# A change to a kernel

A Trainium2 kernel in raw Bass. Each change is traced through the code before it is run; then its result is given, and at the end why.

## The inputs

The reference program's inputs, by name, type and shape:

~~~text
x: float32 [1, 2048, 256]
ctx_1024: float32 [1, 1601, 256]
_lenS2: int32 [1]
L0_xattn_ln_g: float32 [256]
L0_xattn_ln_b: float32 [256]
L0_xattn_Wq: float32 [256, 1024]
L0_xattn_bq: float32 [1024]
L0_xattn_Wk: float32 [256, 1024]
L0_xattn_bk: float32 [1024]
L0_xattn_Wv: float32 [256, 1024]
L0_xattn_bv: float32 [1024]
L0_xattn_Wo: float32 [1024, 256]
L0_xattn_bo: float32 [256]
L0_ffn_gate_w: float32 [8, 256]
L0_ffn_w1: float32 [8, 512, 256]
L0_ffn_w2: float32 [8, 256, 512]
L0_ffn_w3: float32 [8, 512, 256]
~~~

## The kernel

This version passes the check below. Parts that the changes do not touch are left out, as marked.

~~~python
from contextlib import ExitStack
import concourse.bass as bass
from concourse import mybir
P = 128
F32 = mybir.dt.float32
BF16 = mybir.dt.bfloat16
I32 = mybir.dt.int32
U32 = mybir.dt.uint32
ALU = mybir.AluOpType
ACT = mybir.ActivationFunctionType
AX_X = mybir.AxisListType.X
S, D, H, HD = 2048, 256, 16, 64
L = 1601
E, FF = 8, 512
EPS = 1e-5
DT = D // P
KT = -(-L // P)
LP = KT * P
ST = S // P
PAIRS = H // 2
QC = 512
CH = S // QC
QT = QC // P
VW = 2 * HD + 1
BLOCKS = 2 * CH
LAG = 2
PRING = 4
QK_UNITS = 8
FT = FF // P
# ... lines 30 to 35 stand in the diff
    def __init__(self, kt):
        self.kt = kt
        self.gsize = [2] * (kt // 2) + [1] * (kt % 2)
        self.groups = len(self.gsize)
        self.pool_groups = (1, self.groups // 2 + 1)
# ... lines 41 to 52 left out
        self.block_parts = QT * len(self.parts)
        order = [m % self.groups for m in range(-2, self.groups - 2)]
# ... lines 55 to 61 left out
    def parts_of(self, s):
        i, m = divmod(s, self.groups)
        ahead, at = (2, m - self.groups + 2) if m >= self.groups - 2 else (1, m + 2)
        return [(i + ahead, n // len(self.parts), n % len(self.parts)) for n in self.parts_at[at]]
    def part_banks(self, qt, h):
        n = len(self.parts[h])
        first = (len(self.parts) * qt + h) % self.part_slots * n
        return range(first, first + n)
# ... lines 70 to 79 left out
    def unit_block(self, u):
        kind, c = divmod(u, 4)
        n = (QC, self.kc)[kind]
        return kind, slice(c * n, (c + 1) * n), n
def for_key_count(engine, length, program):
    count = engine.value_load(length)
    def choose(plans):
# ... lines 87 to 89 left out
        with engine.If(count <= plans[0] * P):
# ... lines 91 to 94 left out
def need(eng, sem, index, per, count, least=0):
    if isinstance(index, int):
        if per * index + count > 0:
            eng.wait_ge(sem, per * index + count)
    else:
        assert per * least + count > 0
        eng.wait_ge(sem, index * per + count)
def hi_half(ap):
# ... lines 103 to 110 stand in the diff
        def maker(stack):
            def sb(name, shape, dt=F32):
                return stack.enter_context(nc.sbuf_tensor(name, shape, dt))
            def pb(name, shape, dt=F32):
                return stack.enter_context(nc.psum_tensor(name, shape, dt))
            return sb, pb
# ... lines 117 to 123 stand in the diff
        wo_lo = sb("wo_lo", [P, H * HD // P, D], BF16)
        bob = sb("bob", [P, D])
        ident = cst[:, 0:P]
        rank8 = cst[:, P + KT:P + KT + 8]
        with ExitStack() as upto_attend:
            sb, _ = maker(upto_attend)
            XH = sb("XH", [P, DT, S], BF16)
            XL = sb("XL", [P, DT, S], BF16)
            CHI = sb("CHI", [P, DT, LP], BF16)
            CLO = sb("CLO", [P, DT, LP], BF16)
            ropeq = sb("ropeq", [P, 2, S])
            ropek = sb("ropek", [P, 2, LP])
            invalid = sb("invalid", [P, LP], BF16)
            validc = sb("validc", [P, KT])
# ... lines 138 to 141 left out
            wo32 = sb("wo32", [P, H * HD // P, D])
# ... lines 143 to 146 left out
def prepare(nc, sem, maker, have):
    x, ctx_in, length, g, b = (have[k] for k in ("x", "ctx_in", "length", "g", "b"))
    rope, keypos, consts, cst = (have[k] for k in ("rope", "keypos", "consts", "cst"))
    zeros = have["zeros"]
    wo, bo, w_pairs, b_pairs, bv_cols, wo32, bob = (have[k] for k in (
        "wo", "bo", "w_pairs", "b_pairs", "bv_cols", "wo32", "bob"))
    w32, w_hi, w_lo, bqk, w_loaded, w_hi_made, w_lo_made = (have[k] for k in (
        "w32", "w_hi", "w_lo", "bqk", "w_loaded", "w_hi_made", "w_lo_made"))
    XH, XL, CHI, CLO, ropeq, ropek, invalid, validc, ident_b, eps_col, ident = (have[k] for k in (
        "XH", "XL", "CHI", "CLO", "ropeq", "ropek", "invalid", "validc", "ident_b", "eps_col", "ident"))
    NT = KT + ST
    with ExitStack() as ctx:
        sb, pb = maker(ctx)
        Z = sb("Z", [P, NT, D])
        keyb = sb("keyb", [P, LP])
        valid = sb("valid", [P, LP])
        len_i = sb("len_i", [P, 1], I32)
# ... lines 164 to 167 left out
        rounds = [(0, KT), (KT, NT)]
# ... lines 169 to 180 left out
        bo_b = sb("bo_b", [P, D])
# ... lines 182 to 207 left out
        turns = [(CHI, CLO, d, t, min(4, KT - t), 0) for t in range(0, KT, 4) for d in range(DT)]
        turns += [(XH, XL, d, t, min(4, ST - t), KT) for t in range(0, ST, 4) for d in range(DT)]
        C_TURNS = sum(at == 0 for *_, at in turns)
        with nc.Block() as block:
            @block.sync
            def _(sp):
# ... lines 214 to 216 left out
                sp.dma_start(Z[0:L - full, KT - 1, :], ctx_in[0, full:L, :]).then_inc(ctx_loaded, 16)
                sp.dma_start(Z[:, KT:NT, :], x[0].rearrange("(t p) d -> p t d", p=P)).then_inc(x_loaded, 16)
# ... lines 219 to 225 left out
            def _(act):
                act.dma_start(cst[:], consts).then_inc(small_loaded, 16)
# ... lines 228 to 232 left out
                def root(r):
                    act.wait_ge(moments, r + 1)
                    gs = [n for n, group in enumerate(groups) if group[0] == r]
                    act.activation(std[:, gs[0]:gs[-1] + 1, :], mv[:, gs[0]:gs[-1] + 1, :, 1], ACT.Sqrt, scale=(1.0, 1.0 + EPS)[r],
                                   bias=(eps_col, eps2_col)[r][:]).then_inc(std_made, 1)
                def scale(n):
                    hi, lo, d, t, k, at = turns[n]
# ... lines 240 to 243 left out
                def high(n):
                    hi, lo, d, t, k, at = turns[n]
# ... lines 246 to 268 left out
            def _(dve):
                dve.memset(Z[:, KT - 1, :], 0.0).then_inc(tail_clear, 1)
                dve.memset(mv[:], 1.0).then_inc(len_made, 1)
                dve.memset(eps2_col[:], EPS * EPS)
                dve.memset(eps_col[:], EPS).then_inc(consts_made, 1)
# ... lines 274 to 290 left out
                def normalise(r):
                    for n, (rr, t, z) in enumerate(groups):
                        if rr == r:
                            for j in range(t, z):
                                ins = dve.tensor_scalar(Z[:, j, :], Z[:, j, :], mv[:, n, j - t, 0:1], rstd[:, n, j - t:j - t + 1],
                                                        ALU.subtract, ALU.mult)
                            ins.then_inc(x_normed, 1)
                def scale(n):
                    hi, lo, d, t, k, at = turns[n]
# ... lines 300 to 302 left out
                    dve.scalar_tensor_tensor(out=T32[:, n % NS, 0:k * P], in0=tp[n % NB][:, 0:k, :].rearrange("p k c -> p (k c)"),
                                             scalar=gb[:, 0, d:d + 1], in1=b_valid[:, d, t * P:(t + k) * P],
                                             op0=ALU.mult, op1=ALU.add).then_inc(scaled, 1)
                def low(n):
                    hi, lo, d, t, k, at = turns[n]
# ... lines 308 to 313 left out
                dve.tensor_copy(ident_b[:], ident)
                dve.tensor_copy(len_f[:], len_i[:]).then_inc(len_made, 1)
                dve.wait_ge(len_made, 2)
                dve.tensor_scalar(validc[:], cst[:, P:P + KT], len_f[:, 0:1], None, ALU.is_lt).then_inc(valid_cols, 1)
                reciprocals(0)
                dve.wait_ge(valid_cols, 1)
                by_key = rstd[:, 0:C_GROUPS, :].rearrange("p n t -> p (n t)")[:, 0:KT]
                dve.tensor_tensor(by_key, by_key, validc[:], ALU.mult).then_inc(valid_cols, 1)
                dve.wait_ge(valid_cols, 2)
                gs = slice(0, C_GROUPS)
                dve.scalar_tensor_tensor(out=shift[:], in0=mv[:, gs, :, 0], scalar=-1.0, in1=rstd[:, gs, :],
                                         op0=ALU.mult, op1=ALU.mult).then_inc(shift_made, 1)
# ... lines 326 to 339 left out
                for c in range(2):
                    dve.tensor_tensor(ropek[:, c, :], ropeq[:, c, 0:LP], valid[:], ALU.mult)
# ... lines 342 to 345 left out
                dve.tensor_tensor(bob[:], bias_bank[:, 0:D], bo_b[:], ALU.add)
            @block.gpsimd
            def _(pool):
                pool.memset(zeros[:], 0.0)
# ... lines 350 to 354 left out
            def _(pe):
                pe.wait_ge(small_loaded, 32)
                for n, (hi, lo, d, t, k, at) in enumerate(turns):
                    if at == 0:
# ... lines 359 to 363 left out
                    for j in range(k):
                        ins = pe.transpose(tp[n % NB][:, j, :], Z[:, at + t + j, d * P:(d + 1) * P], ident)
# ... lines 366 to 368 left out
                for j in range(J):
                    ins = pe.matmul(bias_bank[:, 0:D], bv[:, j:j + 1].to_broadcast([P, P]), wo32[:, j, :],
                                    start=j == 0, stop=j == J - 1)
                ins.then_inc(bias_ready, 1)
def attend(nc, sem, maker, have):
    XH, XL, CHI, CLO, ropeq, ropek, invalid, validc, ident_b = (have[k] for k in (
        "XH", "XL", "CHI", "CLO", "ropeq", "ropek", "invalid", "validc", "ident_b"))
    w_pairs, b_pairs, o_dram = (have[k] for k in ("w_pairs", "b_pairs", "o_dram"))
    w32, w_hi, w_lo, bqk, w_loaded, w_hi_made, w_lo_made = (have[k] for k in (
# ... lines 378 to 384 stand in the diff
        Q2 = [sb(f"Q2_{a}", [HD + 1, S], BF16) for a in range(2)]
        K1 = [sb(f"K1_{a}", [P, LP], BF16) for a in range(2)]
        K2 = [sb(f"K2_{a}", [HD + 1, LP], BF16) for a in range(2)]
        VV = [sb(f"VV_{a}", [P, KT, VW], BF16) for a in range(2)]
        next_hi = [sb("next_q_hi", [P, S], BF16), sb("next_k_hi", [P, LP], BF16)]
        next_lo = [sb("next_q_lo", [P, S], BF16), sb("next_k_lo", [P, LP], BF16)]
        next_v = sb("next_v", [P, 2, KT, VW], BF16)
        q32 = sb("q32", [P, 4, QC])
        q32s = sb("q32s", [P, 4, QC])
        by_cos = sb("by_cos", [P, 2, QC])
        by_sin = sb("by_sin", [P, QC])
        turned_raw = sb("turned_raw", [P, QC])
        turned = sb("turned", [P, 2, QC])
        key0 = sb("key0", [P, 1])
        prob = sb("prob", [P, PRING, 2, QC])
        prob_lo = sb("prob_lo", [P, PRING, 2, QC], BF16)
        part_max = sb("part_max", [P, 2, QT, 3])
        max_col = sb("max_col", [P, QT], BF16)
        o_raw = sb("o_raw", [P, 2, QT, HD + 1])
        rden = sb("rden", [P, 2, QT])
        o_out = sb("o_out", [P, 2, QT, HD])
        sc = [pb(f"sc{i}", [P, QC]) for i in range(2)]
# ... lines 407 to 433 left out
        def set_of(block_):
            return block_ // CH % 2, block_ % CH
        def body(program, loop_engine):
            for p in range(PAIRS):
                program(p, p == PAIRS - 1)
        with nc.Block() as block:
            @block.tensor
            def _(pe):
                def program(pl):
                    def project(pair, u, least=0):
# ... lines 444 to 451 left out
                        if u < QK_UNITS:
                            kind, cols, n = pl.unit_block(u)
                            hi, lo = ((XH, XL), (CHI, CLO))[kind]
                            steps = [(w, z, d) for d in range(DT) for w, z in ((w_hi, hi), (w_hi, lo), (w_lo, hi))]
                            for j, (w, z, d) in enumerate(steps):
                                ins = pe.matmul(pj[:, 0:n], w[:, kind, d, :], z[:, d, cols], start=j == 0, stop=j == len(steps) - 1)
# ... lines 458 to 464 left out
                    def scores(p, s):
                        i, m = divmod(s, pl.groups)
                        a, c = set_of(i)
                        q = slice(c * QC, (c + 1) * QC)
# ... lines 469 to 516 left out
                    def slot(p, s, last):
# ... lines 518 to 535 left out
                    pe.sem_inc(pv_done, PRING)
# ... lines 537 to 549 left out
            def _(act):
                def program(pl):
                    def load_weights(pair, least=0):
                        need(act, w_lo_made, pair, 1, 0, least)
                        act.dma_start(w32[:], w_pairs[bass.ds(pair, 1)].rearrange("a p k c n -> p (a k) c n")).then_inc(w_loaded, 16)
                        need(act, cos_done, pair, QK_UNITS, 0, least)
                        act.dma_start(bqk[:], b_pairs[bass.ds(pair, 1)].rearrange("a p k -> p (a k)")).then_inc(w_loaded, 16)
# ... lines 557 to 560 left out
                    def evacuate(pair, u, least=0):
                        kind, cols, n = pl.unit_block(u)
                        need(act, pj_ready, pair, pl.units, u + 1, least)
                        need(act, swapped[u % 4], pair, 64 * 2, 64 * (u // 4), least)
                        act.activation(q32[:, u % 4, 0:n], pj[:, 0:n], ACT.Identity,
                                       bias=bqk[:, kind:kind + 1]).then_inc(pj_read_act, 1)
                    def qk_hi(pair, u, least=0):
                        kind, cols, n = pl.unit_block(u)
# ... lines 569 to 572 left out
                        act.activation(next_hi[kind][:, cols], turned[:, u % 2, 0:n], ACT.Copy).then_inc(qk_hi_made, 1)
# ... lines 574 to 600 left out
                    def max_row(p, b_):
                        a, c = set_of(b_)
                        need(act, row_ready, p, BLOCKS, b_ + 1)
                        act.activation(Q2[a][HD:HD + 1, c * QC:(c + 1) * QC], mx[0:1, 0, :], ACT.Copy, scale=-1.0).then_inc(row_made, 1)
                    def slot(p, s, last):
# ... lines 606 to 623 left out
                    act.sem_inc(exp_done, 2)
                    act.sem_inc(o_copied, 2)
# ... lines 626 to 638 left out
            def _(dve):
                def program(pl):
                    def cosines(pair, u, least=0):
                        kind, cols, n = pl.unit_block(u)
                        need(dve, pj_read_act, pair, QK_UNITS, u + 1, least)
                        dve.sem_inc(cos_seen, 1)
                        need(dve, turn_done, pair, QK_UNITS, u - 1, least)
                        dve.scalar_tensor_tensor(out=by_cos[:, u % 2, 0:n], in0=pj[:, 0:n], scalar=bqk[:, kind:kind + 1],
                                                 in1=(ropeq, ropek)[kind][:, 0, cols], op0=ALU.add, op1=ALU.mult).then_inc(cos_done, 1)
                    def first_key(pair, least=0):
# ... lines 649 to 651 left out
                        dve.tensor_tensor(key0[:], by_cos[:, 0, 0:1], by_sin[:, 0:1], ALU.add).then_inc(key0_made, 1)
                    def turn(pair, u, least=0):
                        kind, cols, n = pl.unit_block(u)
                        if kind == 0:
# ... lines 656 to 658 left out
                            dve.tensor_tensor(turned[:, u % 2, 0:n], by_cos[:, u % 2, 0:n], by_sin[:, 0:n], ALU.add).then_inc(turn_done, 1)
# ... lines 660 to 663 left out
                        dve.scalar_tensor_tensor(out=turned[:, u % 2, 0:n], in0=invalid[:, cols], scalar=key0[:, 0:1],
                                                 in1=turned_raw[:, 0:n], op0=ALU.mult, op1=ALU.add).then_inc(turn_done, 1)
                    def v_lo(pair, v, least=0):
                        ts = pl.v_tiles(v)
                        need(dve, v_hi_made, pair, pl.v_units, v + 1, least)
                        for a in range(2):
                            ins = dve.tensor_tensor(next_v[:, a, ts[0]:ts[-1] + 1, 0:HD],
# ... lines 671 to 689 left out
                    def slot(p, s, last):
# ... lines 691 to 715 left out
                    dve.sem_inc(part_read, pl.part_slots)
# ... lines 717 to 738 left out
            def _(pool):
                def program(pl):
# ... lines 741 to 743 left out
                    def sines(pair, u, least=0):
                        kind, cols, n = pl.unit_block(u)
                        need(pool, swapped[u % 4], pair, 64 * 2, 64 * (u // 4 + 1), least)
                        need(pool, turn_done, pair, QK_UNITS, u, least)
                        pool.tensor_tensor(by_sin[:, 0:n], q32s[:, u % 4, 0:n], (ropeq, ropek)[kind][:, 1, cols], ALU.mult).then_inc(sin_done, 1)
                    def sums(pair, u, least=0):
                        kind, cols, n = pl.unit_block(u)
                        need(pool, sin_done, pair, QK_UNITS, u + 1, least)
                        pool.sem_inc(sum_seen, 1)
                        need(pool, cos_done, pair, QK_UNITS, u + 1, least)
                        pool.tensor_tensor(turned_raw[:, 0:n], by_cos[:, u % 2, 0:n], by_sin[:, 0:n], ALU.add).then_inc(sum_made, 1)
                    def qk_lo(pair, u, least=0):
                        kind, cols, n = pl.unit_block(u)
                        need(pool, qk_hi_made, pair, QK_UNITS, u + 1, least)
                        pool.tensor_tensor(next_lo[kind][:, cols], turned[:, u % 2, 0:n], next_hi[kind][:, cols],
# ... lines 759 to 771 left out
                    def output(p, i):
                        need(pool, rden_made, p, BLOCKS, i + 1)
                        need(pool, o_stored[i % 2], p, 16 * BLOCKS // 2, 16 * (i // 2 + 1))
                        pool.tensor_tensor(o_out[:, i % 2, :, :], o_raw[:, i % 2, :, 0:HD], rden[:, i % 2, :].unsqueeze(2).to_broadcast([P, QT, HD]),
                                           ALU.mult).then_inc(o_made, 1)
                    def slot(p, s, last):
# ... lines 778 to 782 left out
                    def pair(p, last):
                        for s in range(LAG, BLOCKS * pl.groups + LAG):
                            slot(p, s, last)
# ... lines 786 to 791 left out
                    pool.sem_inc(o_made, 2)
# ... lines 793 to 802 left out
                    for s in range(LAG):
                        slot(0, s, False)
# ... lines 805 to 807 left out
            def _(sp):
                def program(pl):
                    def swap(pair, u, least=0):
                        kind, cols, n = pl.unit_block(u)
# ... lines 812 to 827 left out
                        sp.dma_start(K1[a][HD:P, 0:n], next_lo[1][r, 0:n]).then_inc(k_loaded[a], 16)
                        sp.dma_start(K2[a][0:HD, 0:n], next_hi[1][r, 0:n]).then_inc(k_loaded[a], 16)
                    def load_v(pair, a):
                        need(sp, v_lo_made, pair, pl.v_units, pl.v_units, 0 if isinstance(pair, int) else 1)
                        sp.dma_start(VV[a][:, 0:pl.kt, :], next_v[:, a, 0:pl.kt, :]).then_inc(v_loaded[a], 16)
# ... lines 833 to 841 stand in the diff
                        rows = o_dram[c * QC:(c + 1) * QC, :].rearrange("(t p) d -> p t d", p=P)
                        sp.dma_start(rows[:, :, bass.ds(p * P + a * HD, HD)], o_out[:, i % 2, :, :]).then_inc(o_stored[i % 2], 16)
                    def pair(p, last):
                        for s in range(LAG, BLOCKS * pl.groups + LAG):
                            if s % pl.groups == 1 and s > pl.groups:
                                store(p, s // pl.groups - 1)
# ... lines 848 to 864 left out
                    for i in range(2):
                        sp.sem_inc(o_stored[i], 16)
# ... lines 867 to 873 left out
                    body(pair, sp)
                    for i in range(2):
                        sp.wait_ge(o_stored[i], 16 + 16 * PAIRS * BLOCKS // 2)
                for_key_count(sp, length, program)
# ... lines 878 to 897 stand in the diff
    J = H * HD // P
    with ExitStack() as ctx:
        sb, pb = maker(ctx)
        o_in = sb("o_in", [P, 2, J * P])
# ... lines 902 to 908 left out
        normed = sb("normed2", [P, 2, D])
# ... lines 910 to 917 left out
        x_in_loaded = [sem(f"x_in_loaded{c}") for c in range(CH)]
# ... lines 919 to 930 left out
        with nc.Block() as block:
            @block.sync
            def _(sp):
                for t in range(ST):
                    if t >= 2:
                        sp.wait_ge(ot_ready, t - 1)
                    sp.dma_start(o_in[:, t % 2, :], o_dram[t * P:(t + 1) * P, :]).then_inc(o_loaded[t % 2], 16)
            @block.scalar
            def _(act):
                def load_x(c):
                    act.dma_start(x1[:, c * QT:(c + 1) * QT, :],
                                  x[0, c * QC:(c + 1) * QC, :].rearrange("(t p) d -> p t d", p=P)).then_inc(x_in_loaded[c], 16)
                load_x(0)
                act.dma_start(gate_sb[:], gate).then_inc(gate_loaded, 16)
# ... lines 945 to 948 left out
                for step in range(STEPS):
# ... lines 950 to 956 left out
                    if 0 <= t < ST:
                        act.wait_ge(mv_made, t + 1)
                        act.activation(std[:, t % 2:t % 2 + 1], mv[:, t % 2, 1:2], ACT.Sqrt, bias=eps_col[:]).then_inc(sd_made, 1)
                    t = step - 4
                    if 0 <= t < ST:
# ... lines 962 to 965 left out
                        act.activation(yrows[:, t, 0:D], normed[:, t % 2, :], ACT.Copy).then_inc(y_hi_made, 1)
# ... lines 967 to 974 left out
                    if step % QT == 0 and step // QT + 1 < CH:
                        load_x(step // QT + 1)
            @block.gpsimd
            def _(pool):
                for step in range(STEPS):
# ... lines 980 to 982 left out
                        pool.tensor_tensor(half(we_lo, n), we32[:, n % WS, :], half(we_hi, n), ALU.subtract).then_inc(we_lo_made, 1)
                    t = step - 4
                    if 0 <= t < ST:
                        pool.wait_ge(y_hi_made, t + 1)
# ... lines 987 to 992 stand in the diff
                        if t % QT == 0:
                            dve.wait_ge(x_in_loaded[t // QT], 16)
                        dve.tensor_tensor(x1[:, t, :], x1[:, t, :], bob[:], ALU.add).then_inc(bias_added, 1)
                        dve.wait_ge(bias_added, t + 1)
                        dve.wait_ge(wp_ready, t + 1)
                        dve.tensor_tensor(x1[:, t, :], wp[t % 2][:, 0:D], x1[:, t, :], ALU.add).then_inc(x1_made, 1)
                        dve.wait_ge(x1_made, t + 1)
                        dve.bn_stats(stats[:, t % 2, :], x1[:, t, :]).then_inc(st_made, 1)
# ... lines 1001 to 1008 left out
                    if 0 <= t < ST:
# ... lines 1010 to 1015 left out
                        dve.tensor_scalar(normed[:, t % 2, :], x1[:, t, :], mv[:, t % 2, 0:1], rstd[:, t % 2:t % 2 + 1],
                                          ALU.subtract, ALU.mult).then_inc(nm_made, 1)
                    t = step - 5
                    if 0 <= t < ST:
                        dve.wait_ge(gp_ready, t + 1)
                        dve.tensor_copy(logits[:, t, :], gp[:, 0:E]).then_inc(gp_read, 1)
            @block.tensor
            def _(pe):
                for step in range(STEPS):
                    t = step
                    if t < ST:
# ... lines 1027 to 1029 left out
                        for j in range(J):
                            ins = pe.transpose(ot[t % 2][:, j // 4, j % 4, :], o_in[:, t % 2, j * P:(j + 1) * P], ident)
                        ins.then_inc(ot_ready, 1)
                    t = step - 1
                    if 0 <= t < ST:
# ... lines 1035 to 1038 left out
                        for n, (z, w, j) in enumerate(steps):
                            ins = pe.matmul(wp[t % 2][:, 0:D], z[:, t % 2, j, :], w[:, j, :], start=n == 0, stop=n == len(steps) - 1)
                        ins.then_inc(wp_ready, 1)
                    t = step - 4
                    if 0 <= t < ST:
# ... lines 1044 to 1046 left out
                        for d in range(DT):
                            ins = pe.transpose(yt[:, d, :], normed[:, t % 2, d * P:(d + 1) * P], ident)
                        ins.then_inc(yt_ready, 1)
                    t = step - 5
                    if 0 <= t < ST:
                        pe.wait_ge(yf_made, t + 1)
                        if t == 0:
                            pe.wait_ge(gate_loaded, 16)
                        else:
                            pe.wait_ge(gp_read, t)
                        for d in range(DT):
                            ins = pe.matmul(gp[:, 0:E], YF[:, t % 2, d, :], gate_sb[:, d, :], start=d == 0, stop=d == DT - 1)
# ... lines 1059 to 1065 stand in the diff
    multiples = cst[:, at + P + E * E:at + P + E * E + ST]
    tile_numbers = cst[:, at + P + E * E + ST:at + P + E * E + ST + MT]
    W3, W2 = DT * FF, 2 * DT * FF
    TURN = 6
    TURNS = (MT - 2) // TURN - 1
    COLS = -(-MT // TURN) * TURN
    with ExitStack() as ctx:
        sb, pb = maker(ctx)
# ... lines 1074 to 1080 left out
        count = sb("count", [P, E])
# ... lines 1082 to 1086 left out
        slot = sb("slot", [P, 2, ST], U32)
# ... lines 1088 to 1090 left out
        ended = sb("ended", [1, MT, E])
        owner_f = sb("owner_f", [1, 2, MT])
        owner = sb("owner", [1, MT], I32)
        scatter_f = sb("scatter_f", [1, 2, MT])
        scatters = sb("scatters", [1, MT], I32)
# ... lines 1096 to 1109 stand in the diff
        pxt = pb("pxt", [P, 2, DT, P], BF16)
        pht = [pb(f"pht{i}", [P, 2, FT, P], BF16) for i in range(2)]
        py = [pb(f"py{i}", [P, 512]) for i in range(2)]
        pc = pb("pc", [P, 512])
        routed, picked, exp_made, chosen_made, counted, slots_made, owner_made, stores_made = (sem(n) for n in (
            "routed", "picked", "exp_made", "chosen_made", "counted", "slots_made", "owner_made", "stores_made"))
        scattered_low, scattered_high = sem("scattered_low"), sem("scattered_high")
        rows_placed = sem("rows_placed")
        load_turn = sem("load_turn")
        x_tile = [sem(f"x_tile{i}") for i in range(TURN)]
        xt_ready, xt_made = sem("xt_ready"), sem("xt_made")
        up1_ready, up3_ready = sem("up1_ready"), sem("up3_ready")
        silu_made = sem("silu_made")
        hid_made = sem("hid_made")
        hid_lo_made = sem("hid_lo_made")
        ht_ready = sem("ht_ready")
        ht_hi_made, ht_lo_made = sem("ht_hi_made"), sem("ht_lo_made")
# ... lines 1127 to 1134 stand in the diff
        def body(program, engine):
            program(0, range(1, MT), True)
        with nc.Block() as block:
            @block.sync
            def _(sp):
# ... lines 1140 to 1164 stand in the diff
                                 x1[:, c * QT:(c + 1) * QT, :]).then_inc(stored, 16)
                sp.wait_ge(stored, 16 * CH)
            @block.scalar
            def _(act):
                def silu(i, q=0):
                    need(act, up1_ready, q, TURN, i + 1)
                    need(act, hid_made, q, TURN, i)
                    act.activation(act_s[:, i % 2, :], p1[:], ACT.Silu).then_inc(silu_made, 1)
                def results(i, q=0):
                    need(act, ht_ready, q, TURN, i + 1)
# ... lines 1175 to 1181 stand in the diff
                        silu(j, q)
                        results(j - 1, q)
                act.sem_inc(y_made, 2)
                act.sem_inc(ht_hi_made, 1)
                act.wait_ge(routed, 1)
                act.activation(ew[:, 0, :], top[:, 2, :], ACT.Exp).then_inc(exp_made, 1)
                silu(0)
                body(turn, act)
# ... lines 1190 to 1220 stand in the diff
                def then(ins):
                    chain[0] += 1
                    ins.then_inc(picked, 1)
                    dve.wait_ge(picked, chain[0])
                def choose():
                    ranks = rank8.unsqueeze(1).to_broadcast([P, ST, E])
                    left = logits
                    for k in range(2):
                        def wide(row):
                            return top[:, row, :].unsqueeze(2).to_broadcast([P, ST, E])
                        then(dve.tensor_reduce(top[:, k, :], left[:], AX_X, ALU.max))
                        then(dve.tensor_tensor(g8[0][:], left[:], wide(k), ALU.is_ge))
                        then(dve.tensor_tensor(g8[1][:], g8[0][:], ranks, ALU.mult))
                        then(dve.tensor_reduce(top[:, 3, :], g8[1][:], AX_X, ALU.max))
                        then(dve.tensor_tensor(pick[k][:], g8[1][:], wide(3), ALU.is_equal))
                        if k == 0:
                            then(dve.scalar_tensor_tensor(out=g8[2][:], in0=pick[0][:], scalar=-3e38, in1=logits[:],
                                                          op0=ALU.mult, op1=ALU.add))
                            left = g8[2]
                    dve.tensor_tensor(chosen[:], pick[0][:], pick[1][:], ALU.add).then_inc(chosen_made, 1)
                    dve.tensor_tensor(top[:, 2, :], top[:, 1, :], top[:, 0, :], ALU.subtract).then_inc(routed, 1)
                def place():
                    dve.wait_ge(counted, 1)
                    then(dve.tensor_copy(count[:], py[0][:, 0:E]))
                    then(dve.tensor_tensor(filled[:], count[:].unsqueeze(2).to_broadcast([P, E, ST]),
                                           multiples.unsqueeze(1).to_broadcast([P, E, ST]), ALU.is_gt))
                    then(dve.tensor_reduce(tiles[:, 0, :], filled[:], AX_X, ALU.add))
                    then(dve.tensor_tensor(tri[:], tiles[:, 0, :].unsqueeze(1).to_broadcast([P, E, E]),
                                           experts_before.rearrange("p (a b) -> p a b", b=E), ALU.mult))
                    then(dve.tensor_reduce(tiles[:, 1, :], tri[:], AX_X, ALU.add))
                    then(dve.tensor_scalar(tiles[:, 3, :], tiles[:, 1, :], float(P), None, ALU.mult))
                    then(dve.tensor_tensor(slot_of[:], pc[:, 0:ST * E].rearrange("p (t e) -> p t e", e=E),
                                           tiles[:, 3, :].unsqueeze(1).to_broadcast([P, ST, E]), ALU.add))
                    for k in range(2):
                        then(dve.tensor_tensor(g8[k][:], slot_of[:], pick[k][:], ALU.mult))
                        then(dve.tensor_reduce(slot_f[:, k, :], g8[k][:], AX_X, ALU.add))
                    then(dve.tensor_tensor(slot_f[:, 2, :], slot_f[:, 0, :], slot_f[:, 1, :], ALU.min))
                    then(dve.tensor_tensor(slot_f[:, 3, :], slot_f[:, 0, :], slot_f[:, 1, :], ALU.max))
                    dve.tensor_copy(slot[:], slot_f[:, 2:4, :]).then_inc(slots_made, 1)
                    then(dve.tensor_tensor(tiles[:, 2, :], tiles[:, 1, :], tiles[:, 0, :], ALU.add))
                    then(dve.tensor_tensor(ended[:], tile_numbers[0:1, :].unsqueeze(2).to_broadcast([1, MT, E]),
                                           tiles[0:1, 2, :].unsqueeze(1).to_broadcast([1, MT, E]), ALU.is_ge))
                    then(dve.tensor_reduce(owner_f[:, 0, :], ended[:], AX_X, ALU.add))
                    then(dve.tensor_scalar(owner_f[:, 1, :], owner_f[:, 0, :], float(E - 1), None, ALU.min))
                    then(dve.tensor_copy(owner[:], owner_f[:, 1, :]))
                    then(dve.tensor_scalar(scatter_f[:, 0, :], tile_numbers[0:1, :], tiles[0:1, 2, 0:1], None, ALU.is_ge))
                    then(dve.tensor_scalar(scatter_f[:, 1, :], scatter_f[:, 0, :], 1.0, None, ALU.add))
                    dve.tensor_copy(scatters[:], scatter_f[:, 1, :]).then_inc(owner_made, 1)
                    for k in range(2):
# ... lines 1270 to 1276 stand in the diff
                    then(dve.tensor_scalar(ew[:, 1, :], ew[:, 0, :], 1.0, None, ALU.add))
                    then(dve.reciprocal(ew[:, 2, :], ew[:, 1, :]))
                    then(dve.tensor_tensor(ew[:, 3, :], ew[:, 0, :], ew[:, 2, :], ALU.mult))
                    then(dve.tensor_tensor(first_low[:, 0, :], slot_f[:, 0, :], slot_f[:, 1, :], ALU.is_lt))
                    then(dve.tensor_tensor(first_low[:, 1, :], slot_f[:, 0, :], slot_f[:, 1, :], ALU.is_gt))
                    for k in range(2):
                        for m in range(2):
                            then(dve.tensor_tensor(ew_part[:, 2 * k + m, :], ew[:, 2 + m, :], first_low[:, (k + m) % 2, :], ALU.mult))
                        then(dve.tensor_tensor(ew_by[:, k, :], ew_part[:, 2 * k, :], ew_part[:, 2 * k + 1, :], ALU.add))
# ... lines 1286 to 1288 left out
                def hidden(i, q=0):
                    need(dve, silu_made, q, TURN, i + 1)
                    need(dve, up3_ready, q, TURN, i + 1)
                    dve.tensor_tensor(hid[:, i % 2, :], act_s[:, i % 2, :], p3[:], ALU.mult).then_inc(hid_made, 1)
# ... lines 1293 to 1307 left out
                dve.sem_inc(hid_made, 1)
                dve.sem_inc(ht_lo_made, 1)
# ... lines 1310 to 1313 left out
                place()
                weights()
                turn_x(0)
                hidden(0)
                turn_x(1)
# ... lines 1319 to 1331 stand in the diff
            def _(pe):
                def turn_x(i, q=0):
                    need(pe, x_tile[i % TURN], q, 16, 16 * (i // TURN + 1))
                    need(pe, xt_made, q, TURN, i)
                    for h in range(2):
                        for d in range(DT):
                            ins = pe.transpose(pxt[:, h, d, :], x_in[:, i % TURN, (h * DT + d) * P:(h * DT + d + 1) * P], ident_b[:])
                    ins.then_inc(xt_ready, 1)
                def up(expert, which, i, q=0):
# ... lines 1341 to 1346 left out
                    for n, (h, w, d) in enumerate(steps):
                        at = which * W3 + d * FF
                        ins = pe.matmul((p1, p3)[which][:], xT[:, i % 2, h, d, :],
                                        w[:, bass.ds(expert, 1), at:at + FF].rearrange("p a c -> p (a c)"),
                                        start=n == 0, stop=n == len(steps) - 1)
                    ins.then_inc((up1_ready, up3_ready)[which], 1)
                def turn_hidden(i, q=0):
# ... lines 1354 to 1356 left out
                    for f in range(FT):
                        pe.transpose(pht[0][:, 0, f, :], hi_half(hid[:, i % 2, :])[:, 2 * f * P + 1:2 * (f + 1) * P:2], ident_b[:])
                    for f in range(FT):
                        ins = pe.transpose(pht[1][:, 0, f, :], hid_lo[:, i % 2, f * P:(f + 1) * P], ident_b[:])
                    ins.then_inc(ht_ready, 1)
                def down(expert, i, q=0):
                    need(pe, ht_hi_made, q, TURN, i + 1 + 1)
                    need(pe, ht_lo_made, q, TURN, i + 1 + 1)
                    need(pe, y_made, q, TURN, i + 1)
                    for f in range(FT):
                        for n, (h, w) in enumerate(((0, we_hi), (0, we_lo), (1, we_hi))):
                            at = W2 + f * D
                            ins = pe.matmul(py[i % 2][:, 0:D], hT[:, i % 2, h, f, :],
                                            w[:, bass.ds(expert, 1), at:at + D].rearrange("p a c -> p (a c)"),
                                            start=f == 0 and n == 0, stop=f == FT - 1 and n == 2)
                    ins.then_inc(down_ready, 1)
                def turn(q, tiles_, last):
                    def owner_of(j):
                        return pe.value_load(owner[0:1, bass.ds(q * TURN + j, 1)], min_val=0, max_val=E - 1)
# ... lines 1376 to 1385 left out
                pe.sem_inc(down_ready, 2)
                pe.wait_ge(chosen_made, 1)
                pe.matmul(pc[:, 0:ST * E], before_b[:], chosen[:].rearrange("p t e -> p (t e)"), start=True, stop=False)
                for t in range(ST - 1):
                    pe.matmul(pc[:, (t + 1) * E:ST * E], ones_b[:], chosen[:, t:t + 1, :].to_broadcast([P, ST - 1 - t, E]),
# ... lines 1391 to 1395 left out
                first = pe.value_load(owner[0:1, 0:1], min_val=0, max_val=E - 1)
                turn_x(0)
                up(first, 0, 0)
                up(first, 1, 0)
                turn_x(1)
                body(turn, pe)
                turn_hidden(MT - 1)
                down(pe.value_load(owner[0:1, MT - 1:MT], min_val=0, max_val=E - 1), MT - 1)
_INS = ["x", "ctx_1024", "_lenS2", "L0_xattn_ln_g", "L0_xattn_ln_b", "w_pairs", "b_pairs", "bv_cols", "L0_xattn_Wo",
        "L0_xattn_bo", "gate", "w_exp", "rope", "keypos", "consts"]
def kernel(**inputs):
# ... lines 1407 to 1410 left out
    order = np.concatenate([np.arange(0, HD, 2), np.arange(1, HD, 2)])
    cols = (np.arange(H)[:, None] * HD + order[None, :]).reshape(-1)
    def by_pair(w):
        return w.reshape(DT, P, PAIRS, P).transpose(2, 1, 0, 3)
    a["w_pairs"] = np.stack([by_pair(a["L0_xattn_Wq"][:, cols]), by_pair(a["L0_xattn_Wk"][:, cols]),
                             by_pair(a["L0_xattn_Wv"])], axis=2)
    a["b_pairs"] = np.stack([a["L0_xattn_bq"][cols].reshape(PAIRS, P), a["L0_xattn_bk"][cols].reshape(PAIRS, P)], axis=2)
    a["bv_cols"] = a["L0_xattn_bv"].reshape(PAIRS, P).T
    a["gate"] = a["L0_ffn_gate_w"].T.reshape(DT, P, E).transpose(1, 0, 2)
# ... lines 1420 to 1446 left out
~~~

## The check

Each version is built for the chip and then run in the instruction-level simulator with its race detector on. The run must end, and the outputs must be finite and agree with the reference within bounds. A version can fail by a data race, a semaphore race, a deadlock, NaN or inf, wrong values, a read of memory that it has not written, or a refusal by the build. The simulator fills memory that was never written with NaN and refuses most reads of bytes that still belong to an earlier tile.

## Change 1, to the kernel above

~~~diff
--- before.py
+++ after.py
@@ -30,6 +30,7 @@
 WC = 2 * DT * FF + FT * D
 MT = (2 * S + E * (P - 1)) // P
 KEY_TILES = (10, 11, 12, 13)
+RW = 2 * D + 2
 CLEAR_ROWS = -(-MT // (PAIRS - 1)) * P
 CLEAR_STEP = (MT * P - CLEAR_ROWS) // (PAIRS - 2)
 class Plan:
@@ -103,8 +104,8 @@
     return ap.bitcast(BF16)
 def build(nc, x, ctx_in, length, g, b, w_pairs, b_pairs, bv_cols, wo, bo, gate, w_exp, rope, keypos, consts, out):
     o_dram = nc.dram_tensor("attention_out", [S, H * HD], F32, kind="Internal").ap()
-    x_slots = nc.dram_tensor("expert_inputs", [MT * P, 2 * D], BF16, kind="Internal").ap()
-    y_slots = nc.dram_tensor("expert_outputs", [MT * P, D], F32, kind="Internal").ap()
+    x_slots = nc.dram_tensor("expert_inputs", [MT * P, RW], BF16, kind="Internal").ap()
+    y_rows = nc.dram_tensor("expert_outputs", [1 + 2 * S, D], F32, kind="Internal").ap()
     with ExitStack() as whole:
         def sem(name):
             return whole.enter_context(nc.semaphore(name))
@@ -117,7 +118,7 @@
         sb, _ = maker(whole)
         cst = sb("cst", [P, 2 * P + KT + E + E * E + ST + MT])
         zeroed = sem("slots_zeroed")
-        zeros = sb("zeros", [P, 2 * D], BF16)
+        zeros = sb("zeros", [P, RW], BF16)
         ident_b = sb("ident_b", [P, P], BF16)
         eps_col = sb("eps_col", [P, 1])
         wo_hi = sb("wo_hi", [P, H * HD // P, D], BF16)
@@ -378,7 +379,7 @@
         "w32", "w_hi", "w_lo", "bqk", "w_loaded", "w_hi_made", "w_lo_made"))
     length = have["length"].unsqueeze(0)
     wo32, wo_hi, wo_lo = (have[k] for k in ("wo32", "wo_hi", "wo_lo"))
-    x_slots, y_slots, zeros, zeroed = (have[k] for k in ("x_slots", "y_slots", "zeros", "zeroed"))
+    x_slots, zeros, zeroed = (have[k] for k in ("x_slots", "zeros", "zeroed"))
     with ExitStack() as ctx:
         sb, pb = maker(ctx)
         Q1 = [sb(f"Q1_{a}", [P, S], BF16) for a in range(2)]
@@ -833,9 +834,7 @@
                     def clear(p):
                         some = bass.ds(p * CLEAR_STEP, CLEAR_ROWS)
                         sp.dma_start(x_slots[some, :].rearrange("(t p) c -> p t c", p=P),
-                                     zeros[:].unsqueeze(1).to_broadcast([P, CLEAR_ROWS // P, 2 * D])).then_inc(zeroed, 16)
-                        sp.dma_start(y_slots[some, :].rearrange("(t p) c -> p t c", p=P),
-                                     zeros[:].bitcast(F32).unsqueeze(1).to_broadcast([P, CLEAR_ROWS // P, D])).then_inc(zeroed, 16)
+                                     zeros[:].unsqueeze(1).to_broadcast([P, CLEAR_ROWS // P, RW])).then_inc(zeroed, 16)
                     def store(p, i):
                         a, c = set_of(i)
                         need(sp, o_made, p, BLOCKS, i + 1 + 2)
@@ -878,20 +877,22 @@
 def experts(nc, sem, maker, have):
     x, gate, w_exp, o_dram, out, wo_hi, wo_lo, bob = (have[k] for k in (
         "x", "gate", "w_exp", "o_dram", "out", "wo_hi", "wo_lo", "bob"))
-    ident, ident_b, eps_col, rank8, cst, x_slots, y_slots, zeroed = (have[k] for k in (
-        "ident", "ident_b", "eps_col", "rank8", "cst", "x_slots", "y_slots", "zeroed"))
+    ident, ident_b, eps_col, rank8, cst, x_slots, y_rows, zeroed = (have[k] for k in (
+        "ident", "ident_b", "eps_col", "rank8", "cst", "x_slots", "y_rows", "zeroed"))
     with ExitStack() as both:
         sb, _ = maker(both)
         x1 = sb("x1", [P, ST, D])
-        yrows = sb("yrows", [P, ST, 2 * D], BF16)
+        yrows = sb("yrows", [P, ST, RW], BF16)
         we_hi = sb("we_hi", [P, E, WC], BF16)
         we_lo = sb("we_lo", [P, E, WC], BF16)
         logits = sb("logits", [P, ST, E])
         project_out(nc, sem, maker, locals())
         mixture(nc, sem, maker, locals())
 def project_out(nc, sem, maker, have):
-    x, gate, o_dram, ident, eps_col, x1, yrows, logits = (have[k] for k in (
-        "x", "gate", "o_dram", "ident", "eps_col", "x1", "yrows", "logits"))
+    x, gate, o_dram, ident, eps_col, x1, yrows, logits, cst = (have[k] for k in (
+        "x", "gate", "o_dram", "ident", "eps_col", "x1", "yrows", "logits", "cst"))
+    at = 2 * P + KT + E + E * E
+    first_row, partition = cst[:, at:at + ST], cst[:, P:P + 1]
     w_exp, we_hi, we_lo = (have[k] for k in ("w_exp", "we_hi", "we_lo"))
     HALF = WC // 2
     wo_hi, wo_lo, bob = (have[k] for k in ("wo_hi", "wo_lo", "bob"))
@@ -987,6 +988,8 @@
                         pool.tensor_tensor(yrows[:, t, D:2 * D], normed[:, t % 2, :], yrows[:, t, 0:D], ALU.subtract).then_inc(y_lo_made, 1)
             @block.vector
             def _(dve):
+                ids = yrows[:].rearrange("p t c -> p (t c)").bitcast(I32).rearrange("p (t c) -> p t c", c=RW // 2)
+                dve.tensor_scalar(ids[:, :, D], first_row, partition, 1.0, ALU.add, ALU.add)
                 for step in range(STEPS):
                     t = step - 2
                     if 0 <= t < ST:
@@ -1059,7 +1062,7 @@
                         ins.then_inc(gp_ready, 1)
 def mixture(nc, sem, maker, have):
     out, x1, yrows, we_hi, we_lo, logits = (have[k] for k in ("out", "x1", "yrows", "we_hi", "we_lo", "logits"))
-    cst, rank8, ident_b, x_slots, y_slots, zeroed = (have[k] for k in ("cst", "rank8", "ident_b", "x_slots", "y_slots", "zeroed"))
+    cst, rank8, ident_b, x_slots, y_rows, zeroed = (have[k] for k in ("cst", "rank8", "ident_b", "x_slots", "y_rows", "zeroed"))
     at = P + KT + E
     rows_before = cst[:, at:at + P]
     experts_before = cst[:, at + P:at + P + E * E]
@@ -1096,14 +1099,14 @@
         below_f = sb("below_f", [1, 2, COLS])
         stores_f = sb("stores_f", [1, 2, 2, TURN])
         stores = sb("stores", [1, 2, TURN], I32)
-        x_in = sb("x_in", [P, TURN, 2 * D], BF16)
+        x_in = sb("x_in", [P, TURN, RW], BF16)
         xT = sb("xT", [P, 2, 2, DT, P], BF16)
         act_s = sb("act_s", [P, 2, FF])
         hid = sb("hid", [P, 2, FF])
         hid_lo = sb("hid_lo", [P, 2, FF], BF16)
         hT = sb("hT", [P, 2, 2, FT, P], BF16)
         y_out = sb("y_out", [P, TURN, D])
-        y_low = yrows[:].rearrange("p t c -> p (t c)").bitcast(F32).rearrange("p (t d) -> p t d", d=D)
+        y_low = yrows[:].rearrange("p t c -> p (t c)").bitcast(F32)[:, 0:ST * D].rearrange("p (t d) -> p t d", d=D)
         y_high = sb("y_high", [P, ST, D])
         p1 = pb("p1", [P, FF])
         p3 = pb("p3", [P, FF])
@@ -1127,8 +1130,9 @@
         down_ready = sem("down_ready")
         y_made = sem("y_made")
         y_stored = [sem(f"y_stored{i}") for i in range(TURN)]
-        low_gathered = sem("low_gathered")
-        high_gathered = [sem(f"high_gathered{c}") for c in range(CH)]
+        high_ids_made = sem("high_ids_made")
+        low_loaded = [sem(f"low_loaded{c}") for c in range(CH)]
+        high_loaded = [sem(f"high_loaded{c}") for c in range(CH)]
         stores_seen = sem("stores_seen")
         weighted = sem("weighted")
         stored = sem("stored")
@@ -1140,25 +1144,33 @@
                 def load(i, q=0):
                     if not isinstance(q, int) or i >= TURN:
                         need(sp, xt_ready, q, TURN, i - TURN + 1)
+                        sp.wait_ge(y_stored[i % TURN], 16 * (i // TURN))
                     sp.sem_inc(load_turn, 1)
                     sp.wait_ge(rows_placed, sp.value_load(scatters[0:1, bass.ds(q * TURN + i, 1)], min_val=1, max_val=2))
                     sp.dma_start(x_in[:, i % TURN, :], x_slots[bass.ds((q * TURN + i) * P, P), :]).then_inc(x_tile[i % TURN], 16)
-                def store(i, q=0):
-                    need(sp, y_made, q, TURN, i + 1 + 2)
-                    sp.dma_start(y_slots[bass.ds((q * TURN + i) * P, P), :], y_out[:, i % TURN, :]).then_inc(y_stored[i % TURN], 16)
+                def wait_stores(k):
+                    for i in range(TURN):
+                        count = sp.value_load(stores[0:1, k, i:i + 1], min_val=16, max_val=16 * MT)
+                        sp.wait_ge(y_stored[i], count)
+                        sp.sem_inc(stores_seen, 1)
+                def load_rows(into, first, loaded):
+                    for c in range(CH):
+                        sp.dma_start(into[:, c * QT:(c + 1) * QT, :],
+                                     y_rows[first + c * QC:first + (c + 1) * QC, :].rearrange("(t p) d -> p t d", p=P)).then_inc(loaded[c], 16)
                 def turn(q, tiles_, last):
                     for j in tiles_:
                         if not last or j + TURN < tiles_.stop:
                             load(j + TURN, q)
-                        store(j - 1, q)
-                for i in range(TURN):
-                    sp.sem_inc(y_stored[i], 16)
                 sp.wait_ge(owner_made, 1)
                 sp.wait_ge(scattered_low, 16 * ST)
                 for i in range(TURN + 1):
                     load(i)
                 body(turn, sp)
-                store(MT - 1)
+                sp.wait_ge(stores_made, 1)
+                wait_stores(0)
+                load_rows(y_low, 1, low_loaded)
+                wait_stores(1)
+                load_rows(y_high, 1 + S, high_loaded)
                 for c in range(CH):
                     sp.wait_ge(weighted, ST + QT * (c + 1))
                     sp.dma_start(out[0, c * QC:(c + 1) * QC, :].rearrange("(t p) d -> p t d", p=P),
@@ -1175,7 +1187,7 @@
                     need(act, down_ready, q, TURN, i + 1)
                     act.activation(hT[:, i % 2, 0, :, :], pht[0][:, 0, :, :], ACT.Copy).then_inc(ht_hi_made, 1)
                     need(act, down_ready, q, TURN, i + 1 + 2)
-                    need(act, y_stored[i % TURN], q, 16, 16 * (i // TURN) + 16)
+                    need(act, y_stored[i % TURN], q, 16, 16 * (i // TURN))
                     act.activation(y_out[:, i % TURN, :], py[i % 2][:, 0:D], ACT.Copy).then_inc(y_made, 1)
                 def turn(q, tiles_, last):
                     for j in tiles_:
@@ -1190,31 +1202,31 @@
                 results(MT - 1)
             @block.gpsimd
             def _(pool):
-                def gather(into, k, t, done):
-                    pool.indirect_dma_start(into[:, t, :], None, y_slots,
-                                            bass.IndirectOffsetOnAxis(slot[:, k, t:t + 1], 0)).then_inc(done, 16)
-                def wait_stores(k):
-                    for i in range(TURN):
-                        count = pool.value_load(stores[0:1, k, i:i + 1], min_val=16, max_val=16 * MT)
-                        pool.wait_ge(y_stored[i], count)
-                        pool.sem_inc(stores_seen, 1)
+                def store(i):
+                    pool.wait_ge(x_tile[i % TURN], 16 * (i // TURN + 1))
+                    pool.wait_ge(y_made, i + 1 + 2)
+                    if i >= 1:
+                        pool.wait_ge(y_stored[(i - 1) % TURN], 16 * ((i - 1) // TURN + 1))
+                    ids = x_in[:, i % TURN, :].bitcast(I32)[:, D:D + 1]
+                    pool.indirect_dma_start(y_rows, bass.IndirectOffsetOnAxis(ids, 0),
+                                            y_out[:, i % TURN, :], None).then_inc(y_stored[i % TURN], 16)
                 pool.sem_inc(rows_placed, 1)
-                pool.wait_ge(zeroed, 32 * (PAIRS - 1))
+                pool.wait_ge(zeroed, 16 * (PAIRS - 1))
                 pool.wait_ge(slots_made, 1)
                 for k in range(2):
+                    if k == 1:
+                        pool.wait_ge(scattered_low, 16 * ST)
+                        ids = yrows[:].rearrange("p t c -> p (t c)").bitcast(I32).rearrange("p (t c) -> p t c", c=RW // 2)[:, :, D]
+                        pool.tensor_scalar(ids, ids, float(S), None, ALU.add).then_inc(high_ids_made, 1)
+                        pool.wait_ge(high_ids_made, 1)
                     for t in range(ST):
                         pool.indirect_dma_start(x_slots, bass.IndirectOffsetOnAxis(slot[:, k, t:t + 1], 0),
                                                 yrows[:, t, :], None).then_inc((scattered_low, scattered_high)[k], 16)
                 pool.wait_ge(scattered_high, 16 * ST)
                 pool.sem_inc(rows_placed, 1)
-                pool.wait_ge(stores_made, 1)
                 pool.wait_ge(scattered_low, 16 * ST)
-                wait_stores(0)
-                for t in range(ST):
-                    gather(y_low, 0, t, low_gathered)
-                wait_stores(1)
-                for t in range(ST):
-                    gather(y_high, 1, t, high_gathered[t // QT])
+                for i in range(MT):
+                    store(i)
             @block.vector
             def _(dve):
                 chain = [0]
@@ -1270,7 +1282,7 @@
                         then(dve.tensor_scalar(below_f[:, k, 0:MT], tile_numbers[0:1, :], tiles[0:1, 2, E - 2 + k:E - 1 + k], None,
                                                ALU.is_lt))
                     then(dve.tensor_reduce(stores_f[:, 0, :, :], below_f[:].rearrange("p k (a b) -> p k b a", b=TURN), AX_X, ALU.add))
-                    then(dve.tensor_scalar(stores_f[:, 1, :, :], stores_f[:, 0, :, :], 16.0, 16.0, ALU.mult, ALU.add))
+                    then(dve.tensor_scalar(stores_f[:, 1, :, :], stores_f[:, 0, :, :], 16.0, None, ALU.mult))
                     dve.tensor_copy(stores[:], stores_f[:, 1, :, :]).then_inc(stores_made, 1)
                 def weights():
                     dve.wait_ge(exp_made, 1)
@@ -1319,13 +1331,12 @@
                 low(0)
                 body(turn, dve)
                 turn_low(MT - 1)
-                dve.wait_ge(low_gathered, 16 * ST)
                 for k, y in enumerate((y_low, y_high)):
                     for t in range(ST):
+                        if t % QT == 0:
+                            dve.wait_ge((low_loaded, high_loaded)[k][t // QT], 16)
                         if k == 1:
                             dve.wait_ge(weighted, t + 1)
-                            if t % QT == 0:
-                                dve.wait_ge(high_gathered[t // QT], 16 * QT)
                         dve.scalar_tensor_tensor(out=x1[:, t, :], in0=y[:, t, :], scalar=ew_by[:, k, t:t + 1],
                                                  in1=x1[:, t, :], op0=ALU.mult, op1=ALU.add).then_inc(weighted, 1)
             @block.tensor
~~~

### Trace

1. The hunks in order.
 - Constants: `RW = 2 * D + 2` = 514.
 - `build`: `x_slots` rows become RW wide, `y_slots` becomes `y_rows` [1+2S, D], and `zeros` widens.
 - `attend`: `clear` issues one DMA where it issued two.
 - `experts` and `project_out`: `yrows` widens. DVE writes int32 ids in word D of each row.
 - `mixture`: `x_in` widens, `y_low` is cut to ST*D words, and `low_loaded`, `high_loaded` and `high_ids_made` are new.
 - SP: `load` gains a `y_stored` wait. `store` and the initial incs of 16 go. `wait_stores` and `load_rows` come in.
 - ACT: the `y_stored` threshold drops by 16.
 - Pool: the gathers go. An in-place add and indirect stores come in.
 - DVE: `stores` loses its +16, and the final waits change.

2. Are the ids the right numbers? In `project_out`, `at` = 2P+KT+E+E*E. In `mixture`, `multiples` starts at (P+KT+E)+P+E*E, which is the same column. `multiples` is compared by `is_gt` with counts to give tile counts, so its columns are 0, 128, …, 1920. `cst[:, P:P+1]` is column 0 of the key indices that `validc` compares with the length, so it is the partition p. The id is 128t+p+1, from 1 to 2048. A row is 514 bf16 = 257 words, and word D = 256 is its last. The operands are [P,16] strided, [P,16] and a [P,1] scalar, all in SBUF. These values are exact in fp32.

3. Does the id write collide with ACT and Pool writing `yrows[:, t, 0:D]` and `D:2*D`? Those end at bf16 column 511, and the id occupies 512 and 513. The scatter that reads ids sits in a later Block and also waits for `slots_made`, the same crossing that the hi and lo halves make. As bf16 halves, ids up to 4096 have low halves up to 0x1000 and high halves of 0, so no half is a NaN pattern.

4. Clearing. MT = 5112/128 rounded down = 39, CLEAR_ROWS = 6*128 = 768, and CLEAR_STEP = 4224/6 = 704. The last p, 6, ends at 4224+768 = 4992 = 39*128. One DMA per call over PAIRS-1 = 7 calls gives 112, and Pool waits for `16 * (PAIRS - 1)` = 112. The call site is left out, but the old 32*7 with two DMAs gives the same call count. `zeros` is memset over its whole width, so an unfilled slot has id 0.

5. The two scatters. k=0 uses ids 1..2048. Before k=1, Pool waits `scattered_low` 16*16 = 256, so every low read of `yrows` has ended before the in-place add of S. `high_ids_made` is awaited before the high DMAs issue, which closes stale ids. High ids run 2049..4096, and `y_rows` has 4097 rows, so the bound holds. The integer add passes through fp32, exact below 2^24.

6. Do high scatters touch tiles that SP already loads? `scatters` is 1 only for tiles below expert 0's end. A token's two experts differ, so its larger slot is never in expert 0. Other tiles wait for `rows_placed` 2, incremented after `scattered_high` reaches 256.

7. Trips of the ring.
 - Tile 0: `store(0)` waits `x_tile[0]` >= 16 and `y_made` >= 3 (2 initial plus results(0)). No predecessor.
 - Tile 6: `load(6)` waits `y_stored[0]` >= 16, so the ids of tile 0 have been read. ACT results(6) waits 16*(6//6) = 16 before overwriting `y_out[0]`. `store(6)` waits `x_tile[0]` >= 32, `y_made` >= 9 and `y_stored[5]` >= 16.
 - Tile 20, slot 2: the load waits `y_stored[2]` >= 48, which stores 2, 8 and 14 supply. The store waits `x_tile[2]` >= 64 and `y_stored[1]` >= 64 from stores 1, 7, 13 and 19.
 - Tile 38: the load is issued at j = 32, and its store waits `y_made` >= 41 = 39+2.

8. Can two stores share a semaphore in flight? The Trainium skill's DMA page warns that two DMAs in flight on one semaphore can satisfy a wait early. Each store waits for the previous one, so only one is in flight. That chain also orders writes to row 0 from different tiles. Within one store, several padding rows may name row 0; the same page says duplicate destinations leave one writer's data. `load_rows` starts at 1 and 1+S, so row 0 is never read.

9. Does `load(6)` before the body deadlock? store(0) needs results(0), which comes after silu(1) and the hidden transpose. Those need the first few tiles, all within loads 0..5, issued before the block. In general `load(i+6)` waits for store(i), whose inputs are a few tiles beyond i, below i+6. Pool reaches its stores after scatters that depend only on DVE `slots_made`, DMA completion and Pool's own in-place add. The left-out PE turn lines do not print the exact lookahead, but the printed `turn_x(1)` prologue indicates about one tile.

10. The final reads. `stores[k]` is 16 times the number of tiles per residue below the cumulative end of expert E-2+k. With the initial 16 gone, removing the +16 agrees. A low slot always lies in an expert up to 6, so k=0 covers all rows 1..2048. k=1 covers all nonempty tiles and hence rows 2049..4096. All residues have at least one: 2048 low rows need at least 16 tiles, so `min_val=16` holds.

11. Do high stores still in flight race with `load_rows(y_low, 1, …)`? Tiles after expert 6's end carry only high ids or 0; the read covers 1..2048. Rows are disjoint. Tiles with low rows have been waited for.

12. `y_low` lies over `yrows`, ids included. Its DMA follows `y_stored` waits, and each store was issued after Pool's wait on `scattered_high`, so the scatter reads and the add are over. Size: 16*256 = 4096 words of the 4112. Row layout `(t p) d -> p t d` from offset 1 matches 128t+p+1.

13. Each `low_loaded[c]` and `high_loaded[c]` gets one DMA, and DVE waits 16 at t%4 == 0. `value_load(stores)` on SP follows `stores_made`. All `have` names used are locals of their callers where printed; the line in `build` that calls `experts` is left out. Growth is 64+24+4 bytes a partition.

14. The riskiest new access is the in-slot id read by `store(i)` against the reload of `x_in`; `sp.wait_ge(y_stored[i % TURN], 16 * (i // TURN))` closes it. What remains is acceptance of I32 offsets and more SP register loads, for which no printed line shows a fault. The forecast is a pass.

Verdict before the run: it passes the check (chance of passing: 84 in 100).

### Result

The version passed the check. It also gave the right result on a Trainium2 chip.

## Why change 1 passed

A near version failed with a data race:

~~~text
RaceCondition: Single-core race (core 0)
WRITE(expert_outputs) without proper synchronization with prior op WRITE(expert_outputs) that updates y_stored4 to 80, but this WRITE only waited on y_stored4 >= 64. Both are SDMA packets (numbered per (queue, engine) ring, over the whole run, in the order their producers registered them): prior is packets on SWDGE queue 0 (qPoolDynamic) engines 8,9,10,11,12,13,14,15 (#60 on engine 0); current is packets on SWDGE queue 0 (qPoolDynamic) engines 12,13,14,15 (#62 on engine 0): the two DMAs spray these bytes over their engines differently (or the simulator does not know which engine moves which by [cut]
[cut]
~~~

From that version to this one:

~~~diff
--- before.py
+++ after.py
@@ -1206,4 +1206,6 @@
                     pool.wait_ge(x_tile[i % TURN], 16 * (i // TURN + 1))
                     pool.wait_ge(y_made, i + 1 + 2)
+                    if i >= 1:
+                        pool.wait_ge(y_stored[(i - 1) % TURN], 16 * ((i - 1) // TURN + 1))
                     ids = x_in[:, i % TURN, :].bitcast(I32)[:, D:D + 1]
                     pool.indirect_dma_start(y_rows, bass.IndirectOffsetOnAxis(ids, 0),
~~~

The easiest place to break is row 0 of `expert_outputs`. Slots that no token fills keep the id 0 from `zeros`, so stores of different tiles can write that row. Two stores must therefore not overlap, even though real ids are unique.

The guard is `pool.wait_ge(y_stored[(i - 1) % TURN], 16 * ((i - 1) // TURN + 1))`, which is exactly what the near version lacks. Its message reports two writes of `expert_outputs`. The earlier one takes `y_stored4` to 80, its fifth store, i = 28. The later one had seen only 64, the value that `load(28)` and `results(28)` already demand.

The later write is likely store 30, and the shared row is likely row 0, but the message is cut and names neither. With the line, store 29 waits for 80 on slot 4, and store 30 waits for store 29.

The deciding rule comes from a skill page and the message agrees: issuing two DMAs on one queue does not order their writes; a wait for the first one's full completion count before the second is issued does. Nothing reads row 0, because `load_rows` starts at 1 and `1 + S`. Harm on a chip from the near version was not run.

The trace in hindsight. The forecast was right. Step 8 decided it: it saw that the chain "also orders writes to row 0 from different tiles", and the near version's race is likely that pair.

Step 9 is false in "issued before the block": `for i in range(TURN + 1):` runs inside the `nc.Block()`, in SP's stream; loads 0 to 5 merely precede `load(6)` and `body(turn, sp)`. Its conclusion stands.

Step 12's "ids included" is not quite true: the id of t = 15 is word 15*257 + 256 = 4111 of `yrows`, past the 4096 words of `y_low`, so only the ids of t = 0 to 14 are overlaid. Its ordering argument is unaffected.

Step 14 named the reload of `x_in` as the riskiest access; the near version's message shows the write after write instead.

Steps 4, 9 and 13 rested partly on left-out lines: the call of `clear`, the lookahead of `turn` on PE and the call of `experts`. The pass settles step 9's deadlock doubt and step 14's doubt about I32 offsets.

To carry over. When an indirect DMA scatters rows and unfilled slots share a dummy destination row, check that each store waits for the previous one's full completion count, since one issuing queue does not order their writes.
